# Attention pipeline: larger probability ring, value and sum matmuls in bursts of four key groups, and the projection, maxima and scratch settings re-timed to match

A Trainium2 kernel in raw Bass, reviewed for correctness before it was run.

## The reference

~~~python
import numpy as np
import jax
import jax.numpy as jnp
def _softmax(x, axis=-1):
    return jax.nn.softmax(x, axis=axis)
def _gelu(x):
    return jax.nn.gelu(x, approximate=True)
def _silu(x):
    return jax.nn.silu(x)
def _sigmoid(x):
    return jax.nn.sigmoid(x)
def _layernorm(x, axis=-1, eps=1e-05):
    m = jnp.mean(x, axis=axis, keepdims=True)
    v = jnp.var(x, axis=axis, keepdims=True)
    return (x - m) / jnp.sqrt(v + eps)
def _scatter_add(tgt, idx, src, axis=0):
    return tgt.at[idx].add(src)
def _segment_sum(src, seg, n):
    return jax.ops.segment_sum(src, seg, n)
kernel_name = 'mk_seq_postln_d1_jaxref_r4_c802eb'
def setup_inputs(seed: int=0):
    np.random.seed(seed)
    _w = jnp.asarray
    def _L0_attn_setup():
        import jax, jax.numpy as jnp
        import numpy as np
        import math
        D_MODEL = 512
        NUM_HEADS = 16
        HEAD_DIM = D_MODEL // NUM_HEADS
        key = jax.random.key(seed)
        k_x, k_wqkv, k_bqkv, k_wo, k_bo = jax.random.split(key, 5)
        B, S = (2, 512)
        scale = 1.0 / math.sqrt(D_MODEL)
        return {'x': jax.random.normal(k_x, (B, S, D_MODEL), dtype=jnp.float32), 'w_qkv': jax.random.normal(k_wqkv, (3 * D_MODEL, D_MODEL), dtype=jnp.float32) * scale, 'b_qkv': jax.random.normal(k_bqkv, (3 * D_MODEL,), dtype=jnp.float32) * 0.01, 'w_out': jax.random.normal(k_wo, (D_MODEL, D_MODEL), dtype=jnp.float32) * scale, 'b_out': jax.random.normal(k_bo, (D_MODEL,), dtype=jnp.float32) * 0.01}
    _L0_attn_in = _L0_attn_setup()
    def _L0_ffn_setup():
        import jax, jax.numpy as jnp
        import numpy as np
        @jax.custom_vjp
        def ste_sign(x):
            return jnp.sign(x)
        def _ste_fwd(x):
            return (jnp.sign(x), None)
        def _ste_bwd(_, g):
            return (g,)
        ste_sign.defvjp(_ste_fwd, _ste_bwd)
        D_MODEL = 512
        D_HIDDEN = 2048
        key = jax.random.key(seed)
        k_x, k_up, k_dn = jax.random.split(key, 3)
        x = jax.random.normal(k_x, (2, 512, D_MODEL), dtype=jnp.float32)
        up_weight = jax.random.normal(k_up, (D_HIDDEN, D_MODEL), dtype=jnp.float32) * 0.02
        down_weight = jax.random.normal(k_dn, (D_MODEL, D_HIDDEN), dtype=jnp.float32) * 0.02
        up_scale = jnp.ones((D_HIDDEN,), dtype=jnp.float32)
        down_scale = jnp.ones((D_MODEL,), dtype=jnp.float32)
        output_scale = jnp.ones((1,), dtype=jnp.float32)
        return {'x': x, 'up_weight': up_weight, 'down_weight': down_weight, 'up_scale': up_scale, 'down_scale': down_scale, 'output_scale': output_scale}
    _L0_ffn_in = _L0_ffn_setup()
    _d = {'L0_attn_x': _L0_attn_in['x'], 'L0_attn_w_qkv': _L0_attn_in['w_qkv'], 'L0_attn_b_qkv': _L0_attn_in['b_qkv'], 'L0_attn_w_out': _L0_attn_in['w_out'], 'L0_attn_b_out': _L0_attn_in['b_out'], 'L0_ffn_up_weight': _L0_ffn_in['up_weight'], 'L0_ffn_down_weight': _L0_ffn_in['down_weight'], 'L0_ffn_up_scale': _L0_ffn_in['up_scale'], 'L0_ffn_down_scale': _L0_ffn_in['down_scale'], 'L0_ffn_output_scale': _L0_ffn_in['output_scale']}
    _x0 = _d['L0_attn_x']
    _d['L0_attn_x'] = jax.random.normal(jax.random.fold_in(jax.random.key(seed), 1), (2, 1024, 512), dtype=_x0.dtype)
    del _x0
    return _d
def reference(L0_attn_x, L0_attn_w_qkv, L0_attn_b_qkv, L0_attn_w_out, L0_attn_b_out, L0_ffn_up_weight, L0_ffn_down_weight, L0_ffn_up_scale, L0_ffn_down_scale, L0_ffn_output_scale):
    def _L0_attn_ref(x, w_qkv, b_qkv, w_out, b_out):
        import jax, jax.numpy as jnp
        import numpy as np
        import math
        D_MODEL = 512
        NUM_HEADS = 16
        HEAD_DIM = D_MODEL // NUM_HEADS
        B, S, D = x.shape
        H, Hd = (NUM_HEADS, HEAD_DIM)
        qkv = jnp.einsum('bsd,ed->bse', x, w_qkv) + b_qkv
        qkv = qkv.reshape(B, S, 3, H, Hd)
        q = jnp.transpose(qkv[:, :, 0], (0, 2, 1, 3))
        k = jnp.transpose(qkv[:, :, 1], (0, 2, 1, 3))
        v = jnp.transpose(qkv[:, :, 2], (0, 2, 1, 3))
        scores = jnp.einsum('bhqd,bhkd->bhqk', q, k) / math.sqrt(Hd)
        causal = jnp.triu(jnp.full((S, S), -jnp.inf, dtype=scores.dtype), k=1)
        scores = scores + causal[None, None]
        attn = jax.nn.softmax(scores, axis=-1)
        out = jnp.einsum('bhqk,bhkd->bhqd', attn, v)
        out = jnp.transpose(out, (0, 2, 1, 3)).reshape(B, S, D)
        return jnp.einsum('bsd,ed->bse', out, w_out) + b_out
    def _L0_ffn_ref(x, up_weight, down_weight, up_scale, down_scale, output_scale):
        import jax, jax.numpy as jnp
        import numpy as np
        @jax.custom_vjp
        def ste_sign(x):
            return jnp.sign(x)
        def _ste_fwd(x):
            return (jnp.sign(x), None)
        def _ste_bwd(_, g):
            return (g,)
        ste_sign.defvjp(_ste_fwd, _ste_bwd)
        D_MODEL = 512
        D_HIDDEN = 2048
        up_w = ste_sign(up_weight)
        down_w = ste_sign(down_weight)
        hidden = jnp.einsum('bsd,hd->bsh', x, up_w) * up_scale
        hidden = jax.nn.relu(hidden)
        out = jnp.einsum('bsh,dh->bsd', hidden, down_w) * down_scale
        return out * output_scale
    x = L0_attn_x
    x = _layernorm(x + _L0_attn_ref(x, L0_attn_w_qkv, L0_attn_b_qkv, L0_attn_w_out, L0_attn_b_out), axis=-1)
    x = _layernorm(x + _L0_ffn_ref(x, L0_ffn_up_weight, L0_ffn_down_weight, L0_ffn_up_scale, L0_ffn_down_scale, L0_ffn_output_scale), axis=-1)
    return x
_drawn_inputs = setup_inputs
def setup_inputs(seed=0):
    import zlib
    import numpy as np
    out = dict(_drawn_inputs(seed))
    spreads = {'L0_ffn_up_scale': (1.0, 0.2), 'L0_ffn_down_scale': (1.0, 0.2)}
    factors = {'L0_attn_b_qkv': 6.112, 'L0_attn_b_out': 6.961}
    for name, (base, spread) in spreads.items():
        noise = np.random.default_rng([zlib.crc32(name.encode()), seed]).standard_normal(out[name].shape)
        drawn = base * np.exp(spread * noise) if base else spread * noise
        out[name] = jnp.asarray(drawn.astype(out[name].dtype))
    for name, factor in factors.items():
        out[name] = (out[name] * factor).astype(out[name].dtype)
    return out
~~~

## The kernel before

This version passed the check below.

Parts that the change does not touch are left out, as marked.

~~~python
import numpy as np
import concourse.bass as bass
from concourse import mybir
from contextlib import ExitStack
FP32 = mybir.dt.float32
FP32R = mybir.dt.float32r
BF16 = mybir.dt.bfloat16
ALU = mybir.AluOpType
ACT = mybir.ActivationFunctionType
AXIS_X = mybir.AxisListType.X
P = 128
BATCH, SEQ, D, HEADS, FF = 2, 1024, 512, 16, 2048
HD = D // HEADS
TOKENS = BATCH * SEQ
DC = D // P
GROUPS = D // P
GH = P // HD
HALF = 512
QT = SEQ // P
STEPS = BATCH * GROUPS
SCALE = float(HD) ** -0.5
NEG = -3.0e38
EPS = 1e-5
PIECES = [(f, j, h) for f in range(2) for j in range(4 * (f + 1)) for h in range(GH)]
NP = len(PIECES)
RING = 14
DIAG = [n for n, (f, j, h) in enumerate(PIECES) if j >= 4 * f]
ND = len(DIAG)
PAIRED = [13, 13, 19.6, 19.6, 28, 28, 36, 36, 44, 44, 52, 52]
PAIRED_NORM = [19.7, 19.71, 19.72, 19.73, 52.05, 52.06, 52.07, 52.08]
ALONE = [[11.2, 13.5, 15.7, 18.3, 24, 28, 31.5, 36, 39.5, 43, 46.5, 50.3],
         [10, 12.4, 15, 17.5, 24, 28, 31.5, 35, 38.5, 42.5, 46, 48.6]]
ALONE_NORM = [[18.4, 18.41, 18.42, 18.43, 50.4, 50.41, 50.42, 50.43],
              [17.6, 17.61, 17.62, 17.63, 48.7, 48.71, 48.72, 48.73]]
MAXIMA = ([11.5 + 0.5 * u for u in range(3)] + [13.4 + 0.48 * u for u in range(13)]
          + [26.3 + 0.6 * u for u in range(3)] + [28.4 + 0.53 * u for u in range(14)] + [37.5 + 0.66 * u for u in range(15)])
BLOCK = [(1, 2, 0.5, 0.98, 13.05, 15.8, 18.5), (1, 3, 13.3, 0.5, 19.65, 22.4, 24.8),
         (2, 0, 20.5, 1.2, 34.4, 37.2, 40), (2, 1, 36.3, 0.6, 44.05, 46.8, 49.2)]
LAST_BLOCK = [(1, 2, 4.2, 0.48, 9.9, 12.5, 14.9), (1, 3, 11.9, 0.45, 17.1, 19.9, 22.2)]
FIRST_ADD, LAST_ADD = 4, 8
NA = 3 * GH
ADDING = STEPS - 2
UNITS = [(h, i, c) for f in range(2) for c in range(f + 1) for h in range(GH) for i in range(4 * f, 4 * f + 4)]
NU = len(UNITS)
NU0 = 4 * GH
NU1 = 33
NB = 4
PROJ = [(0, 0), (1, 0), (0, 1), (1, 1)]
PARTS = [(0, 0), (1, 0), (0, 1)]
VT = TOKENS // P
VSTAGE = 3
NJOBS = 18
CH = TOKENS // HALF
TT = HALF // P
HM = FF // P
FIRST_UP = NP * STEPS + 0.5
def wait(eng, sem, value):
    if value > 0:
        eng.wait_ge(sem, value)
def piece_cols(n):
    f, j, _ = PIECES[n]
    lo = max(HALF * f, P * j)
    return lo, HALF * (f + 1) - lo, lo - HALF * f
def plan():
    todo = []
    def put(slot, what, s=0, n=0):
        todo.append((slot, len(todo), (what, s, n)))
    for n in range(8):
        put(-200, "x", 0, n)
    for c in range(DC):
        put(-200, "w_low", 0, c)
    for k in range(NB):
        for m in range(12):
            put(-190 + 10 * k, "proj", 0, 12 * k + m)
        put(-190 + 10 * k, "full", 0, k)
        put(-190 + 10 * k, "high", 0, k)
        put(-190 + 10 * k, "keep", 0, k)
        if k > 0:
            put(-190 + 10 * k, "stack", 0, k - 1)
        if k == 1:
            for c in range(DC):
                put(-179, "wv", 0, c)
    put(-155, "stack", 0, NB - 1)
    for n in range(8):
        put(-178 if n < DC else -168, "load_x", 1, n)
        put(-136 + 2 * n, "x", 1, n)
    put(-153, "load_w", 1)
    put(-119, "ones", 0)
    lone = 4
    for j in range(VT):
        for q in range(4):
            at = -150 + 4 * j + q
            put(at, "v", j, q)
            if j >= lone:
                u = 4 * (j - lone) + q
                put(at, "max", 0, u)
                if u == NU1 - 1:
                    put(at, "shift", 0, 0)
        put(at, "vout", j)
    for k, at in enumerate((-114, -106)):
        for m in range(12):
            put(at + 0.3 * m, "proj", 1, 12 * k + m)
        put(at + 5, "full", 1, k)
        put(at + 5, "high", 1, k)
        put(at + 6.5, "keep", 1, k)
        put((-104.5, -97)[k], "stack", 1, k)
    put(-104, "v_rows", 0)
    put(-1, "ones", 1)
    put(0.9, "row_max", 0, 1)
    put(1.2, "shift", 0, 1)
    for s in range(STEPS):
        t = NP * s
        for n in range(NP):
            put(t + n, "score", s, n)
        paired = s < STEPS - 2
        for g, at in enumerate(PAIRED if paired else ALONE[s % 2]):
            put(t + at, "pv", s, g)
            if g < FIRST_ADD or g >= LAST_ADD or s >= ADDING:
                put(t + at, "sum", s, g)
        if s < ADDING:
            for a in range(NA):
                put(t + 21.7 + 1.3 * a, "add", s, a)
            put(t + 43.9, "sum_added", s)
        for q, at in enumerate(PAIRED_NORM if paired else ALONE_NORM[s % 2]):
            put(t + at, "norm", s, q)
            if q % 4 == 3:
                put(t + at + 4.9, "store", s, q // 4)
        if s + 1 < STEPS:
            for u, at in enumerate(MAXIMA):
                put(t + at, "max", s + 1, u)
            put(t + 36.02, "shift", s + 1, 0)
            put(t + 47.2, "row_max", s + 1, 1)
            put(t + (51.9 if s + 2 < STEPS else 48.2), "shift", s + 1, 1)
            put(t + 17, "v_rows", s + 1)
        for ahead, k, at, each, evict, keep, fill in BLOCK if s < STEPS - 2 else LAST_BLOCK:
            if s + ahead < STEPS:
                for m in range(12):
                    put(t + at + each * m, "proj", s + ahead, 12 * k + m)
                put(t + evict, "full", s + ahead, k)
                put(t + evict + 0.05, "high", s + ahead, k)
                put(t + keep, "keep", s + ahead, k)
                put(t + fill, "stack", s + ahead, k)
    for g in range(1, GROUPS):
        at = NP * (2 * g - 2) + 19.5
        put(at, "w_high", g)
        for c in range(DC):
            put(at, "w_low", g, c)
        if g + 1 < GROUPS:
            put(at + 6.5, "load_w", g + 1)
    late = NP * (STEPS - 2)
    put(late + 30.5, "consts")
    signs = [late + 23, late + 25.5] + [late + 29 + 4.6 * k for k in range(4)] + [late + 50.2 + 4.5 * k for k in range(4)]
    signs += [late + 88, late + 92] + [FIRST_UP + 1, FIRST_UP + 3] + [FIRST_UP + 7 + 2 * k for k in range(4)]
    for k, at in enumerate(signs):
        put(late + 17.2 if k < 2 else signs[k - 2] + (3 if k < 4 else 0.5), "job", 0, k)
        put(at, "sign", 0, k)
    last = NP * (STEPS - 1)
    put(late + 30, "fetch", 0)
    put(late + 31, "fetch_x", 0)
    put(last + 12, "fetch", 1)
    for i in range(4):
        put(late + 38 + 2 * i, "split", 0, i)
        put(late + 46.5 + 1.3 * i, "bias", 0, i)
        for m in range(12):
            put(last + 0.5 + 5.2 * i + 0.42 * m, "attn", 0, 12 * i + m)
        put(last + 5.8 + 5.2 * i, "y", 0, i)
        put(last + 23 + i, "norm1", 0, i)
        put(last + 26 + 2.5 * i, "turn", 0, i)
    put(last + 22.5, "std1", 0)
    for i in range(CH):
        t = FIRST_UP + 16 * i
        for m in range(HM):
            put(t + m, "up", i, m)
            if i < CH - 1 or m < HM - 2:
                put(t + m + 2.5, "down", i, m)
        if i == CH - 1:
            for q in range(TT):
                put(t + 17, "finish", i, q)
        for q in range(TT):
            put(t + 17.55, "z", i, q)
            put(t + 18.6 + q, "ln2", i, q)
            put(t + 19.5 + q, "out", i, q)
        if i + 1 < CH:
            if i:
                put(t - 4, "fetch", i + 1)
            put(t + 0.5, "fetch_x", i + 1)
            for q in range(TT):
                put(t + 2.2 + 0.7 * q, "split", i + 1, q)
                put(t + 3 + q, "bias", i + 1, q)
                for m in range(12):
                    put(t + 5.2 + 2 * q, "attn", i + 1, 12 * q + m)
                put(t + 6 + 2 * q, "y", i + 1, q)
                put(t + 6.7 + 2 * q, "ln1", i + 1, q)
                put(t + 7.4 + 2 * q, "turn", i + 1, q)
    return [x for _, _, x in sorted(todo)]
def build(nc, x_rows, x_cols, w_qk, w_v, b_qk, b_v, w_out, b_out, up_w, down_w, up_s, down_s, out_s, out):
    top = ExitStack()
    with top:
        def sem(name):
            return top.enter_context(nc.semaphore(name))
        def sb(ctx, name, shape, dt, side=None):
            return ctx.enter_context(nc.sbuf_tensor(name, shape, dt, side=side))
        def pb(name):
            return top.enter_context(nc.psum_tensor(name, [P, HALF], FP32))
        heads_dram = nc.dram_tensor("heads_t", [GROUPS, P, TOKENS], FP32, kind="Internal").ap()
        qk_dram = nc.dram_tensor("qk_parts", [2, NB, P, 2, HALF], FP32, kind="Internal").ap()
        v_dram = nc.dram_tensor("v_all", [GROUPS, BATCH, P, QT, P], FP32, kind="Internal").ap()
        s_const = sem("consts_ready")
        s_x = [sem(f"x_loaded{i}") for i in range(RING)]
        s_xh = sem("x_high_ready")
        s_xl = [sem("x_low_ready_dve"), sem("x_low_ready_pool")]
# ... lines 212 to 297 left out
        stack = [stack0, stack1]
        probs = sb(left, "probs", [P, RING, HALF], FP32)
        added = sb(left, "added", [P, GH, HALF], FP32)
        v_rows = sb(left, "v_rows", [P, 2, QT, P], FP32)
# ... lines 302 to 348 left out
        def proj_bank(s, k):
            return ps_score[0] if s == 0 and k % 2 or s == 1 and k == 0 else ps_proj
        def down_at(m):
            return HM - 2 - m + 2 * (m % 2)
        def heads_in(s):
            return heads_raw if s else h1_even
        def score_bank(s, n):
            return (ps_score + [ps_proj, ps_unit[2]])[n % 4] if s == STEPS - 1 else ps_score[n % 2]
        def hidden_used(eng, steps):
            if steps > 0 and steps % HM:
# ... lines 359 to 361 left out
        def x_piece(b, n):
            f, c = n // DC, n % DC
            p = 8 * b + n
            return c, b * SEQ + f * HALF, p, probs[:, p % RING, :]
        todo = plan()
        block = top.enter_context(nc.Block())
        @block.sync
        def _(sp):
            def load_x(b, n):
                c, t0, p, dst = x_piece(b, n)
                if p >= RING:
                    sp.wait_ge(s_xh, p - RING + 1)
                    sp.wait_ge(s_xl[0], p - RING + 1)
                sp.dma_start(dst, x_cols[c * P:(c + 1) * P, t0:t0 + HALF]).then_inc(s_x[p % RING], 16)
            def load_w(g):
                if g:
# ... lines 378 to 388 left out
            for what, s, n in todo:
# ... lines 390 to 404 left out
                if what == "stack":
# ... lines 406 to 412 left out
                    wait(sp, s_score, NP * (s - 2) + (16, 32, NP, NP)[n])
                    for quad, part in enumerate(((0, 0, 1), (0, 1, 0))[t]):
                        sp.dma_start(stack[s % 2][quad * HD:(quad + 1) * HD, 1 - t, f, :, :].bitcast(FP32),
                                     qk_dram[s % 2, n, :, part, :].rearrange("(h d) q -> d h q", d=HD)
# ... lines 417 to 433 left out
                if what == "job":
# ... lines 435 to 439 left out
                    if n < 2:
                        src = w_out[:, n * 2 * HALF:(n + 1) * 2 * HALF]
                    else:
                        src = (up_w, down_w)[(n - 2) // 8][(n - 2) % 8 // 2, :, (n % 2) * 2 * HALF:(n % 2 + 1) * 2 * HALF]
                    sp.dma_start(raw[:, n % 2, :], src).then_inc(s_raw[n % 2], 16)
# ... lines 445 to 467 left out
        def _(pool):
# ... lines 469 to 478 left out
            for what, s, n in todo:
# ... lines 480 to 507 left out
                if what == "score" and n in DIAG:
                    pool.wait_ge(s_exp, NP * s + n + 1)
                    tile = probs[:, (NP * s + n) % RING, 0:P]
                    nc.gpsimd.affine_select(out=tile, in_=tile, compare_op=ALU.is_ge, fill=0.0, base=0,
                                            pattern=[[1, P]], channel_multiplier=-1).then_inc(s_mask, 1)
                if what == "add":
# ... lines 514 to 516 left out
                    if n < GH:
                        wait(pool, s_used, GH * s - GH + h + 1)
                        other = probs[:, (k - GH) % RING, :]
                    else:
                        pool.wait_ge(s_add, NA * s + n - GH + 1)
                        other = added[:, h, :]
                    nc.gpsimd.tensor_tensor(added[:, h, :], other, probs[:, k % RING, :], ALU.add).then_inc(s_add, 1)
                if what == "sign" and n < 2:
                    pool.wait_ge(s_sign, n + 1)
                    nc.gpsimd.tensor_tensor(wo[1][:, 2 * n:2 * n + 2, :].rearrange("p c e -> p (c e)"), raw[:, n, :],
                                            wo[0][:, 2 * n:2 * n + 2, :].rearrange("p c e -> p (c e)").bitcast(FP32),
                                            ALU.subtract).then_inc(s_wol, 1)
                if what == "ln2" and s == CH - 1:
                    pool.wait_ge(s_z, TT * s + n + 1)
                    pool.wait_ge(s_h1, TT * s + n + 1)
                    nc.gpsimd.tensor_tensor(z_sb[:, n, :], z_sb[:, n, :], h1[s % 2][:, n, :], ALU.add).then_inc(s_zr, 1)
                if what == "bias":
                    if s == 0 and n == 0:
                        pool.wait_ge(s_c2, 64)
                    pool.wait_ge(s_xt[n], 16 * (s + 1))
                    nc.gpsimd.tensor_tensor(x_tile[:, n, :], x_tile[:, n, :], b_out_sb[:, :],
                                            ALU.add).then_inc(s_xb, 1)
                if what == "up":
                    pool.wait_ge(s_hdh, HM * s + n + 1)
                    hidden_used(pool, HM * s + n - 2)
                    nc.gpsimd.tensor_tensor(hid[1][:, (HM * s + n) % 3, :], hid_raw[:, n % 2, :],
                                            hid[0][:, (HM * s + n) % 3, :].bitcast(FP32), ALU.subtract).then_inc(s_hdl, 1)
        @block.scalar
        def _(act):
            for n in range(4):
                c, t0, p, dst = x_piece(0, n)
                act.dma_start(dst, x_cols[c * P:(c + 1) * P, t0:t0 + HALF]).then_inc(s_x[p], 16)
            for what, s, n in todo:
                if what == "x":
                    c, t0, p, src = x_piece(s, n)
                    act.wait_ge(s_x[p % RING], 16 * (p // RING + 1))
                    nc.scalar.activation(xs[0][:, c, t0:t0 + HALF], src, ACT.Copy).then_inc(s_xh, 1)
                if what == "vout":
                    act.wait_ge(s_ve, s + 1)
                    act.dma_start(v_dram[:, s // QT, :, s % QT, :].rearrange("g p e -> p g e"),
                                 v_stage[:, s % VSTAGE, :].rearrange("p (g e) -> p g e", g=GROUPS)).then_inc(s_vs[s % VSTAGE], 16)
                if what == "wv":
                    if n == 0:
                        act.wait_ge(s_wvd, 16)
                    nc.scalar.activation(wv[0][:, n, :], wv_raw[:, n, :], ACT.Copy).then_inc(s_wvh, 1)
                if what == "full":
                    if s == 0 and n == 0:
                        act.wait_ge(s_bias, 16)
                    act.wait_ge(s_proj, NB * s + n + 1)
                    wait(act, s_lo, NB * s + n)
                    nc.scalar.activation(qk_full[:, :], proj_bank(s, n)[:, :], ACT.Identity,
                                         bias=bias_sb[:, s // 2, PROJ[n][0]:PROJ[n][0] + 1])
                if what == "high":
                    k, t = NB * s + n, PROJ[n][0]
                    wait(act, s_keep[k % 2], 16 * (k // 2))
                    nc.scalar.activation(parts[:, k % 2, 0, :], proj_bank(s, n)[:, :],
                                         ACT.Identity, bias=bias_sb[:, s // 2, t:t + 1]).then_inc(s_qk, 1)
                if what == "shift":
                    wait(act, s_md[1 - n], 32 * (s + n))
                    act.wait_ge(s_mt, 2 * s + n + 1)
                    nc.scalar.activation(shift_h[:, :], ps_turn[n][0:NU0, 0:P], ACT.Copy,
                                         scale=-1.0).then_inc(s_mh, 1)
                if what == "score":
                    _, width, _ = piece_cols(n)
                    off = P if width == P else 0
                    if s == 0 and n == 0:
                        act.wait_ge(s_xl[0], 8)
                        act.wait_ge(s_xl[1], 8)
                    act.wait_ge(s_score, NP * s + n + 1)
                    wait(act, s_pv, NP * s + n - RING + 1)
                    k = n - RING - GH * FIRST_ADD
                    if s < ADDING and 0 <= k < GH * (LAST_ADD - FIRST_ADD):
                        act.wait_ge(s_add, NA * s + (k if k < GH else k - GH) + 1)
                    nc.scalar.activation(probs[:, (NP * s + n) % RING, 0:width], score_bank(s, n)[:, off:off + width],
                                         ACT.Exp, scale=SCALE).then_inc(s_exp, 1)
                if what == "sign":
                    act.wait_ge(s_raw[n % 2], 16 * (n // 2 + 1))
                    src = raw[:, n % 2, :]
                    if n < 2:
                        nc.scalar.activation(wo[0][:, 2 * n:2 * n + 2, :].rearrange("p c e -> p (c e)"), src,
                                             ACT.Copy).then_inc(s_sign, 1)
                    elif n < 10:
                        if n == 6:
                            act.wait_ge(s_score, NP * (STEPS - 1))
                        k = (n - 2) % 4
                        nc.scalar.activation(up_sb[(n - 2) // 4][:, 2 * k:2 * k + 2, :, :].rearrange("p m c e -> p (m c e)"),
                                             src, ACT.Sign).then_inc(s_sign, 1)
                    else:
                        if n == 14:
                            act.wait_ge(s_pv, NP * STEPS)
                            act.wait_ge(s_st[1], 16 * STEPS)
                        if n == 10:
                            for k in range(NB):
                                act.wait_ge(s_stack[k], 48 * STEPS)
                            act.wait_ge(s_lo, NB * STEPS)
                        nc.scalar.activation(down_sb[:, 2 * (17 - n):2 * (18 - n), :].rearrange("p m e -> p (m e)"),
                                             src, ACT.Sign).then_inc(s_sign, 1)
                if what == "split":
                    if n == 0:
                        act.wait_ge(s_hl, 16 * (s + 1))
                        wait(act, s_up, HM * (s - 1))
                        if s == 0:
                            act.wait_ge(s_proj, NB * STEPS)
                        if s == 1:
                            act.wait_ge(s_score, NP * STEPS)
                    nc.scalar.activation(turned[s % 2][0][:, n, :], heads_in(s)[:, n, :], ACT.Copy).then_inc(s_hh, 1)
                if what == "std1":
                    act.wait_ge(s_mom, TT)
                    nc.scalar.activation(std1[:, :], mom1[:, :, 1], ACT.Sqrt, bias=eps[:, :]).then_inc(s_sq1, TT)
                if what == "ln1":
                    act.wait_ge(s_mom, TT * s + n + 1)
                    nc.scalar.activation(std1[:, n:n + 1], mom1[:, n, 1:2], ACT.Sqrt, bias=eps[:, :]).then_inc(s_sq1, 1)
                if what == "turn":
                    act.wait_ge(s_tt, TT * s + n + 1)
                    nc.scalar.activation(turned[s % 2][0][:, :, n * P:(n + 1) * P],
                                         ps_turn2[:, :].rearrange("p (c q) -> p c q", c=DC),
                                         ACT.Copy).then_inc(s_th, 1)
                if what == "up":
                    if s == 0 and n == 0:
                        act.wait_ge(s_c2, 64)
                        act.wait_ge(s_score, NP * STEPS)
                    act.wait_ge(s_up, HM * s + n + 1)
                    wait(act, s_hdl, HM * s + n - 1)
                    nc.scalar.activation(hid_raw[:, n % 2, :], ps_up[n % 2][:, :], ACT.Relu,
                                         scale=up_scale[:, n:n + 1]).then_inc(s_hr, 1)
                if what == "out":
                    act.wait_ge(s_mom2, TT * s + n + 1)
                    nc.scalar.activation(std2[:, n % 2:n % 2 + 1], mom2[:, n % 2, 1:2], ACT.Sqrt, bias=eps[:, :]).then_inc(s_sq2, 1)
        @block.vector
        def _(dve):
            dve.wait_ge(s_wd, 16)
            nc.vector.tensor_copy(ws[0][:, :, :, :], w_raw[:, :, :, :]).then_inc(s_wh, 1)
            bn = 0
            rs = 0
            for what, s, n in todo:
                if what == "x" and s == 0:
                    c, t0, p, src = x_piece(0, n)
                    dve.wait_ge(s_xh, p + 1)
                    nc.vector.tensor_tensor(xs[1][:, c, t0:t0 + HALF], src, xs[0][:, c, t0:t0 + HALF].bitcast(FP32),
                                            ALU.subtract).then_inc(s_xl[0], 1)
                if what == "vout":
                    if s == 0:
                        dve.wait_ge(s_bv, 16)
                    dve.wait_ge(s_vp, s + 1)
                    wait(dve, s_vs[s % VSTAGE], 16 * (s // VSTAGE))
                    nc.vector.tensor_tensor(v_stage[:, s % VSTAGE, :], v_bank[s % 3][:, :], v_bias,
                                            ALU.add).then_inc(s_ve, 1)
                if what == "w_high":
                    dve.wait_ge(s_wd, 16 * (s + 1))
                    dve.wait_ge(s_proj, 2 * NB * s)
                    nc.vector.tensor_copy(ws[0][:, :, :, :], w_raw[:, :, :, :]).then_inc(s_wh, 1)
                if what == "max":
                    if s == 0 and n == 0:
                        dve.wait_ge(s_const, 7)
                    h, i, c = UNITS[n]
                    col = i // 4 * NU0 + h * 4 + i % 4
                    if n == 0 or n == NU0:
                        wait(dve, s_mt, 2 * s + n // NU0 - 1)
                    dve.wait_ge(s_unit, NU * s + n + 1)
                    if c == i // 4:
                        width = P * (i % 4 + 1)
                        nc.vector.tensor_tensor_reduce(ps_unit[n % 3][:, 0:width], ps_unit[n % 3][:, 0:width],
                                                       causal[:, HALF - width:], 1.0, NEG, ALU.add, ALU.max,
                                                       maxes[:, 0, col:col + 1]).then_inc(s_max, 1)
                    else:
                        nc.vector.tensor_reduce(maxes[:, 1, col:col + 1], ps_unit[n % 3][:, :], AXIS_X,
                                                ALU.max).then_inc(s_max, 1)
                if what == "row_max":
                    dve.wait_ge(s_max, NU * (s + 1))
# ... lines 686 to 693 left out
                if what == "norm":
                    f, q = n // 4, n % 4
                    cols = slice(q * P, (q + 1) * P)
                    dve.wait_ge(s_pv, NP * s + (NP if f else 4 * GH))
                    if q == 0:
                        wait(dve, s_norm, QT * s + n)
# ... lines 700 to 777 left out
        def _(pe):
            for what, s, n in todo:
                if what == "proj":
                    k, m = n // 12, n % 12
                    t, f = PROJ[k]
                    (wp, xp), c = PARTS[m // DC if m < DC or s == 0 else 3 - m // DC], m % DC
                    b, g = s % 2, s // 2
                    t0 = b * SEQ + f * HALF
# ... lines 786 to 818 left out
                if what == "max":
                    h, i, c = UNITS[n]
                    width = P * (i % 4 + 1) if c == i // 4 else HALF
                    f = i // 4
                    if n == 0 or n == NU0:
# ... lines 824 to 833 left out
                if what == "shift":
                    if s == 0 and n == 0:
                        pe.wait_ge(s_const, 7)
                    if n == 0:
                        pe.wait_ge(s_max, NU * s + NU1 - 2)
                    else:
                        pe.wait_ge(s_mc, s + 1)
                    nc.tensor.transpose(ps_turn[n][0:NU0, 0:P], row_max[:, :] if n else maxes[:, 0, 0:NU0],
                                        ident[:, :]).then_inc(s_mt, 1)
                if what == "score":
                    f, j, h = PIECES[n]
                    lo, width, _ = piece_cols(n)
                    off = P if width == P else 0
                    if n == 0:
                        pe.wait_ge(s_md[0], 32 * (s + 1))
# ... lines 849 to 863 left out
                    nc.tensor.matmul(score_bank(s, n)[:, 0:width + off],
                                     stack[s % 2][0:98, 0, j // 4, h, j % 4 * P:(j % 4 + 1) * P],
                                     stack[s % 2][0:98, 1, f, h, lo - off - HALF * f:lo + width - HALF * f],
                                     start=True, stop=True).then_inc(s_score, 1)
                if what == "sum_added":
                    for h in range(GH):
                        rows = slice(h * HD, (h + 1) * HD)
                        pe.wait_ge(s_add, NA * s + NA - GH + h + 1)
                        nc.tensor.matmul(ps_sum[rows, :], ones[:, :], added[:, h, :], start=True, stop=False,
                                         tile_position=(0, h * HD)).then_inc(s_used, 1)
                if what in ("pv", "sum"):
                    f, j, _ = PIECES[GH * n]
                    _, width, at = piece_cols(GH * n)
                    if what == "pv" and j == 0:
                        wait(pe, s_norm, QT * s + 4 * f)
                        if f == 0:
                            pe.wait_ge(s_vl[s % 2], 16 * (s // 2 + 1))
                    for h in range(GH):
                        k = GH * n + h
                        rows = slice(h * HD, (h + 1) * HD)
                        tile = probs[:, (NP * s + k) % RING, 0:width]
                        args = dict(start=(j == 0), stop=(j == 4 * f + 3), tile_position=(0, h * HD))
                        if what == "sum":
                            nc.tensor.matmul(ps_sum[rows, at:at + width], ones[:, :], tile, **args).then_inc(s_pv, 1)
                            continue
                        if k in DIAG:
                            pe.wait_ge(s_mask, ND * s + DIAG.index(k) + 1)
                        else:
                            pe.wait_ge(s_exp, NP * s + k + 1)
                        mm = nc.tensor.matmul(ps_heads[rows, at:at + width], v_rows[:, s % 2, j, rows], tile, **args)
                        if s < ADDING and FIRST_ADD <= n < LAST_ADD:
                            mm.then_inc(s_pv, 1)
# ... lines 896 to 904 left out
                    if m == 0:
                        wait(pe, s_y, TT * s + i - (s == 0))
                    mm = nc.tensor.matmul(ps_attn[s > 0][i % 2][:, :], turned[s % 2][xp][:, c, i * P:(i + 1) * P], wo[wp][:, c, :],
                                          start=(m == 0), stop=(m == 11))
                    if m == 11:
                        mm.then_inc(s_at, 1)
                if what == "turn":
                    pe.wait_ge(s_h1, TT * s + n + 1)
                    wait(pe, s_tl, TT * s + n)
                    if s == 0 and n == 0:
                        pe.wait_ge(s_max, NU * STEPS)
                    for c in range(DC):
                        mm = nc.tensor.transpose(ps_turn2[:, c * P:(c + 1) * P], h1[s % 2][:, n, c * P:(c + 1) * P],
                                                 ident[:, :])
                    mm.then_inc(s_tt, 1)
                if what == "up":
                    if n == 0:
                        pe.wait_ge(s_tl, TT * (s + 1))
                        if s == 0:
                            pe.wait_ge(s_exp, NP * STEPS - 1)
                    if s == 0 and n == 1:
                        pe.wait_ge(s_exp, NP * STEPS)
                    if s == 0:
                        pe.wait_ge(s_sign, 3 + n // 2)
                    wait(pe, s_hr, HM * s + n - 1)
                    for m in range(2 * DC):
                        mm = nc.tensor.matmul(ps_up[n % 2][:, :], up_sb[n // 8][:, n % 8, m % DC, :],
                                              turned[s % 2][m // DC][:, m % DC, :],
                                              start=(m == 0), stop=(m == 2 * DC - 1))
                    mm.then_inc(s_up, 1)
                if what == "down":
                    if s == 0:
                        pe.wait_ge(s_sign, 11 + n // 2)
                    pe.wait_ge(s_hdl, HM * s + n + 1)
                    if s == 0 and n == 0:
                        pe.wait_ge(s_exp, NP * STEPS)
                    for i in range(TT):
                        if s == 0 and n == 0 and i == 2:
                            pe.wait_ge(s_norm, QT * STEPS)
                        if n == 0:
                            wait(pe, s_z, TT * (s - 1) + i + 1)
                        for part in range(2):
                            mm = nc.tensor.matmul(ps_down[i][:, :], hid[part][:, (HM * s + n) % 3, i * P:(i + 1) * P],
                                                  down_sb[:, down_at(n), :], start=(n == 0 and part == 0),
                                                  stop=(n == HM - 1 and part == 1))
                        if n == HM - 1 and i < TT - 1:
                            mm.then_inc(s_dt, 1)
                    if n == HM - 1:
                        mm.then_inc(s_dt, 1)
                    else:
                        mm.then_inc(s_dn, 1)
                if what == "finish":
                    for m in (HM - 2, HM - 1):
                        pe.wait_ge(s_hdl, HM * s + m + 1)
                        for part in range(2):
                            mm = nc.tensor.matmul(ps_down[n][:, :], hid[part][:, (HM * s + m) % 3, n * P:(n + 1) * P],
                                                  down_sb[:, down_at(m), :], start=False, stop=(m == HM - 1 and part == 1))
                    mm.then_inc(s_dt, 1)
def kernel(L0_attn_x, L0_attn_w_qkv, L0_attn_b_qkv, L0_attn_w_out, L0_attn_b_out, L0_ffn_up_weight,
           L0_ffn_down_weight, L0_ffn_up_scale, L0_ffn_down_scale, L0_ffn_output_scale):
    import concourse.bacc as bacc
    from concourse.bass_utils import run_bass_kernel_spmd
    x = np.asarray(L0_attn_x).reshape(TOKENS, D)
    w_qkv = np.asarray(L0_attn_w_qkv).reshape(3, D, D)
    arrays = {
        "x_rows": x,
        "x_cols": x.T,
        "w_qk": w_qkv[:2].reshape(2, GROUPS, P, DC, P).transpose(1, 4, 3, 0, 2),
        "w_v": w_qkv[2].reshape(D, DC, P).transpose(2, 1, 0),
        "b_qk": np.asarray(L0_attn_b_qkv).reshape(3, GROUPS, P)[:2].transpose(2, 1, 0),
        "b_v": np.asarray(L0_attn_b_qkv).reshape(3, D)[2],
        "w_out": np.asarray(L0_attn_w_out).reshape(D, DC, P).transpose(2, 1, 0).reshape(P, DC * D),
        "b_out": np.asarray(L0_attn_b_out),
        "up_w": np.asarray(L0_ffn_up_weight).reshape(4, 4, P, DC, P).transpose(0, 4, 1, 3, 2).reshape(4, P, 4 * HALF),
        "down_w": np.asarray(L0_ffn_down_weight).reshape(D, 4, 4, P).transpose(1, 3, 2, 0).reshape(4, P, 4 * HALF),
        "up_s": np.asarray(L0_ffn_up_scale).reshape(HM, P).T,
        "down_s": np.asarray(L0_ffn_down_scale),
        "out_s": np.asarray(L0_ffn_output_scale),
    }
    arrays = {name: np.ascontiguousarray(a) for name, a in arrays.items()}
    nc = bacc.Bacc("TRN2", target_bir_lowering=False, num_devices=1)
    nc.disable_value_cache = True
    args = [nc.dram_tensor(name, a.shape, FP32, kind="ExternalInput").ap() for name, a in arrays.items()]
    out = nc.dram_tensor("out", (TOKENS, D), FP32, kind="ExternalOutput").ap()
    build(nc, *args, out)
    got = run_bass_kernel_spmd(nc, [arrays], core_ids=[0])
    return got.results[0]["out"].reshape(BATCH, SEQ, D)
~~~

## The change

The ring of exponentiated score tiles grows from 14 to 20 slots, so the tensor engine can run the value and row-sum matmuls of four key groups in one burst instead of two. Projection blocks, row-maximum units and the folded-sum matmul move to new slots in the plan, so that evictions on the scalar engine fall into the bursts. The added ring space is paid for by a smaller dynamic DMA scratch, and the wait that guards the down-weight overlay moves by one chunk to follow the new layout.

~~~diff
--- before.py
+++ after.py
@@ -22,21 +22,20 @@
 NEG = -3.0e38
 EPS = 1e-5
 PIECES = [(f, j, h) for f in range(2) for j in range(4 * (f + 1)) for h in range(GH)]
 NP = len(PIECES)
-RING = 14
+RING = 20
 DIAG = [n for n, (f, j, h) in enumerate(PIECES) if j >= 4 * f]
 ND = len(DIAG)
-PAIRED = [13, 13, 19.6, 19.6, 28, 28, 36, 36, 44, 44, 52, 52]
-PAIRED_NORM = [19.7, 19.71, 19.72, 19.73, 52.05, 52.06, 52.07, 52.08]
+FOURS = [19.6] * 4 + [36] * 4 + [52] * 4
+FOURS_NORM = [19.7, 19.71, 19.72, 19.73, 52.05, 52.06, 52.07, 52.08]
 ALONE = [[11.2, 13.5, 15.7, 18.3, 24, 28, 31.5, 36, 39.5, 43, 46.5, 50.3],
          [10, 12.4, 15, 17.5, 24, 28, 31.5, 35, 38.5, 42.5, 46, 48.6]]
 ALONE_NORM = [[18.4, 18.41, 18.42, 18.43, 50.4, 50.41, 50.42, 50.43],
               [17.6, 17.61, 17.62, 17.63, 48.7, 48.71, 48.72, 48.73]]
-MAXIMA = ([11.5 + 0.5 * u for u in range(3)] + [13.4 + 0.48 * u for u in range(13)]
-          + [26.3 + 0.6 * u for u in range(3)] + [28.4 + 0.53 * u for u in range(14)] + [37.5 + 0.66 * u for u in range(15)])
-BLOCK = [(1, 2, 0.5, 0.98, 13.05, 15.8, 18.5), (1, 3, 13.3, 0.5, 19.65, 22.4, 24.8),
-         (2, 0, 20.5, 1.2, 34.4, 37.2, 40), (2, 1, 36.3, 0.6, 44.05, 46.8, 49.2)]
+MAXIMA = [10.2 + 0.57 * u for u in range(16)] + [25.6 + 0.66 * u for u in range(32)]
+BLOCK = [(1, 2, 0.5, 0.75, 9.7, 12.5, 15), (1, 3, 10.2, 0.77, 19.65, 22.4, 24.8),
+         (2, 0, 21, 1.2, 36.05, 38.8, 41.3), (2, 1, 38.3, 1.1, 52.1, 54.9, 57.4)]
 LAST_BLOCK = [(1, 2, 4.2, 0.48, 9.9, 12.5, 14.9), (1, 3, 11.9, 0.45, 17.1, 19.9, 22.2)]
 FIRST_ADD, LAST_ADD = 4, 8
 NA = 3 * GH
 ADDING = STEPS - 2
@@ -111,18 +110,18 @@
     for s in range(STEPS):
         t = NP * s
         for n in range(NP):
             put(t + n, "score", s, n)
-        paired = s < STEPS - 2
-        for g, at in enumerate(PAIRED if paired else ALONE[s % 2]):
+        fours = s < STEPS - 2
+        for g, at in enumerate(FOURS if fours else ALONE[s % 2]):
             put(t + at, "pv", s, g)
             if g < FIRST_ADD or g >= LAST_ADD or s >= ADDING:
                 put(t + at, "sum", s, g)
         if s < ADDING:
             for a in range(NA):
                 put(t + 21.7 + 1.3 * a, "add", s, a)
-            put(t + 43.9, "sum_added", s)
-        for q, at in enumerate(PAIRED_NORM if paired else ALONE_NORM[s % 2]):
+            put(t + 51.9, "sum_added", s)
+        for q, at in enumerate(FOURS_NORM if fours else ALONE_NORM[s % 2]):
             put(t + at, "norm", s, q)
             if q % 4 == 3:
                 put(t + at + 4.9, "store", s, q // 4)
         if s + 1 < STEPS:
@@ -601,9 +600,9 @@
                         k = (n - 2) % 4
                         nc.scalar.activation(up_sb[(n - 2) // 4][:, 2 * k:2 * k + 2, :, :].rearrange("p m c e -> p (m c e)"),
                                              src, ACT.Sign).then_inc(s_sign, 1)
                     else:
-                        if n == 14:
+                        if n == 15:
                             act.wait_ge(s_pv, NP * STEPS)
                             act.wait_ge(s_st[1], 16 * STEPS)
                         if n == 10:
                             for k in range(NB):
@@ -981,9 +980,9 @@
         "down_s": np.asarray(L0_ffn_down_scale),
         "out_s": np.asarray(L0_ffn_output_scale),
     }
     arrays = {name: np.ascontiguousarray(a) for name, a in arrays.items()}
-    nc = bacc.Bacc("TRN2", target_bir_lowering=False, num_devices=1)
+    nc = bacc.Bacc("TRN2", target_bir_lowering=False, num_devices=1, dynamic_dma_scratch_size=1024)
     nc.disable_value_cache = True
     args = [nc.dram_tensor(name, a.shape, FP32, kind="ExternalInput").ap() for name, a in arrays.items()]
     out = nc.dram_tensor("out", (TOKENS, D), FP32, kind="ExternalOutput").ap()
     build(nc, *args, out)
~~~

## The check

The check is the build for the chip, then a run in the instruction-level simulator with its race detector on. The run must end, and the outputs must be finite and agree with the reference within bounds. The ways it can end:

A. it passes
B. a data race: two accesses to the same memory (SBUF, PSUM or DRAM) that nothing orders, a PSUM bank conflict among them
C. a semaphore race: a wait that different increments can meet, or an increment or clear that is not ordered with a wait and can change what the wait sees
D. deadlock or hang: instructions wait on each other for ever, whether the build finds the cycle, the simulator stops, or the run times out
E. NaN or inf turns up in an output or on the way
F. wrong values: finite, but they differ from the reference by more than the check allows
G. a read of memory that was never written or still holds another tile's data, or an access out of bounds
H. the build refuses the kernel: no space, an operand or instruction that the hardware rules do not allow, or a check of the builder such as low-precision accumulation
I. the chip stops the program with an error

## The review, before the run

**Ring occupancy: safe on the `s_pv` side.** Bursts sit at 19.6, 36 and 52.
- At 19.6, pieces 0..19 are live. At 36, pieces 16..35 are live, and score 36 is queued just before the burst. At 52, pieces 32..47 plus four of the next step are live, which makes exactly 20.
- Exp 36 needs `s_pv` ≥ 17. Score 38 should need its bank back from exp 36, and it follows the burst, so this is no cycle.
- `pv` and `sum` at one slot keep insertion order, so `s_pv` still counts pieces in order.

**Ring reuse against the Pool adds: doubtful.** Groups 4..7 (pieces 16..31) raise `s_pv` at the `ps_heads` matmul. Pool also reads those tiles in `add`, so `s_pv` alone does not free them. The second guard on ACT is `k = n - RING - GH * FIRST_ADD` with `0 <= k < 16`.
- With RING = 14, k = n − 30, and n = 30..45 covers all 16 tiles.
- With RING = 20, k = n − 36, and n stops at 47, so k reaches only 11. The last wait asks for eight adds of the step.
- Adds 8..11 read pieces 28..31, in ring slots 8..11. The writers of those slots are exps 0..3 of step s+1, since 48 % 20 = 8. There k is negative and no `s_add` wait is made.

Other orderings from add 8 to exp (s+1, 0):
- `sum_added` waits for all adds but moved from 43.9 to 51.9, behind scores 0..3 of the next step.
- Masks 32..47 are consumed only by the burst at 52.
- If Pool makes the low part, as the separate `qk_full` copy suggests, ACT's next `s_lo` wait after the adds is at 52.1.
- Score (s+1, 0) waits on `s_md[0]`, whose transfer is planned at 36.02. Nothing visible makes that transfer wait for the adds.

So a Pool read and an ACT write of the same slot are unordered from step 0 to step 1. Elapsed time probably separates them, but no semaphore does.

**Projection bank: also broken.** For s ≥ 2, `proj_bank` is always `ps_proj`.
- Block (2, 1) runs at 38.3 + 1.1m, so m = 10 and 11 fall at 49.3 and 50.4, with eviction at 52.1.
- Block (1, 2) of the next loop pass targets the same step and starts at 48 + 0.5 = 48.5, before those two matmuls.
- Its first matmul must wait for the previous block's eviction. That eviction needs `s_proj` from m = 11, which lies behind it in the same PE queue. PE then stops.
- Without such a wait, two accumulation groups would mix in one bank.
- The old plan ended this block at 42.9 and evicted it at 44.05, so it had no overlap.

**Which comes first.** Score (1, 0) is at slot 48, ahead of the stuck matmul at 48.5. Exp (1, 0) can therefore still run and write slot 8 while add 8 of step 0 is unordered with it. A detector that checks each access reports the race before the simulator runs dry. A detector that reports only at the end would show the hang instead.

**Checked and found safe.**
- Shift 0 at 36.02 now precedes unit 32 (36.16). It still follows unit 30 and precedes unit 33, which fits its `NU1 - 2` wait.
- Step s+1's first maxima at 10.2 follow the stack fill at 57.4 − 48 = 9.4.
- `added` reuse is held by `s_used`, and `ps_sum` restart by the `s_norm` wait at group 4.
- The 16 input pieces now fit the ring without wrapping.
- Capacity: the ring adds 12 KiB per partition. If the scratch was the usual 16 KiB, 15 KiB is returned.
- The overlay shift from `n == 14` to `n == 15` is plausible but depends on layout lines not shown.

The least trusted place is ACT's `s_add` guard, with the projection table close behind.

A 2%, B 51%, C 1%, D 38%, E 1%, F 2%, G 2%, H 3%, I 0%.

Forecast: B

## The result

The version failed with a data race.

~~~text
RaceCondition: Single-core race (core 0)
WRITE(probs) without proper synchronization with prior op READ(probs) which is Pool instruction #68, but this WRITE is only synchronized with Pool instructions through #66.
Prior Instruction I-747 :  PL TensorTensor wait:S[probs_added]>=5 out=[dt.float32@added_set:[[2048, 128], [1, 512]]] in=[dt.float32@added_set:[[2048, 128], [1, 512]], dt.float32@probs_set+4096:[[10240, 128], [1, 512]]] op=AluOpType.add  update:S[probs_added]++1
Current Instruction I-1983 : ACT Activation wait:S[probs_used]>=29 out=[dt.float32@probs_set+4096:[[10240, 128], [1, 512]]] in=[dt.float32@ps_score0_set:[[512, 128], [1, 512]], 0, 0.1767766952966369, 0] func=ActivationFunctionType.Exp  update:S[probs_ready]++1
~~~

## The repair

A later version passed the same check. Against the failing version:

~~~diff
--- before.py
+++ after.py
@@ -27,19 +27,19 @@
 DIAG = [n for n, (f, j, h) in enumerate(PIECES) if j >= 4 * f]
 ND = len(DIAG)
 FOURS = [19.6] * 4 + [36] * 4 + [52] * 4
 FOURS_NORM = [19.7, 19.71, 19.72, 19.73, 52.05, 52.06, 52.07, 52.08]
 ALONE = [[11.2, 13.5, 15.7, 18.3, 24, 28, 31.5, 36, 39.5, 43, 46.5, 50.3],
          [10, 12.4, 15, 17.5, 24, 28, 31.5, 35, 38.5, 42.5, 46, 48.6]]
 ALONE_NORM = [[18.4, 18.41, 18.42, 18.43, 50.4, 50.41, 50.42, 50.43],
               [17.6, 17.61, 17.62, 17.63, 48.7, 48.71, 48.72, 48.73]]
 MAXIMA = [10.2 + 0.57 * u for u in range(16)] + [25.6 + 0.66 * u for u in range(32)]
-BLOCK = [(1, 2, 0.5, 0.75, 9.7, 12.5, 15), (1, 3, 10.2, 0.77, 19.65, 22.4, 24.8),
+BLOCK = [(1, 2, 4.3, 0.5, 10.15, 13, 15.5), (1, 3, 10.7, 0.74, 19.65, 22.4, 24.8),
          (2, 0, 21, 1.2, 36.05, 38.8, 41.3), (2, 1, 38.3, 1.1, 52.1, 54.9, 57.4)]
 LAST_BLOCK = [(1, 2, 4.2, 0.48, 9.9, 12.5, 14.9), (1, 3, 11.9, 0.45, 17.1, 19.9, 22.2)]
 FIRST_ADD, LAST_ADD = 4, 8
 NA = 3 * GH
 ADDING = STEPS - 2
 UNITS = [(h, i, c) for f in range(2) for c in range(f + 1) for h in range(GH) for i in range(4 * f, 4 * f + 4)]
 NU = len(UNITS)
 NU0 = 4 * GH
 NU1 = 33
@@ -577,21 +577,21 @@
                                          scale=-1.0).then_inc(s_mh, 1)
                 if what == "score":
                     _, width, _ = piece_cols(n)
                     off = P if width == P else 0
                     if s == 0 and n == 0:
                         act.wait_ge(s_xl[0], 8)
                         act.wait_ge(s_xl[1], 8)
                     act.wait_ge(s_score, NP * s + n + 1)
                     wait(act, s_pv, NP * s + n - RING + 1)
-                    k = n - RING - GH * FIRST_ADD
-                    if s < ADDING and 0 <= k < GH * (LAST_ADD - FIRST_ADD):
-                        act.wait_ge(s_add, NA * s + (k if k < GH else k - GH) + 1)
+                    s0, k = (NP * s + n - RING) // NP, (n - RING) % NP - GH * FIRST_ADD
+                    if 0 <= s0 < ADDING and 0 <= k < GH * (LAST_ADD - FIRST_ADD):
+                        act.wait_ge(s_add, NA * s0 + (k if k < GH else k - GH) + 1)
                     nc.scalar.activation(probs[:, (NP * s + n) % RING, 0:width], score_bank(s, n)[:, off:off + width],
                                          ACT.Exp, scale=SCALE).then_inc(s_exp, 1)
                 if what == "sign":
                     act.wait_ge(s_raw[n % 2], 16 * (n // 2 + 1))
                     src = raw[:, n % 2, :]
                     if n < 2:
                         nc.scalar.activation(wo[0][:, 2 * n:2 * n + 2, :].rearrange("p c e -> p (c e)"), src,
                                              ACT.Copy).then_inc(s_sign, 1)
                     elif n < 10:
~~~

## Which parts matter

Each of these was run through the same check:

- only the part of the repair at lines 36 to 36 (from `BLOCK = [(1, 2, 0.5, 0.75, 9.7, 12.5, 15), (1, 3, 10.2, 0.77, 19.65, 2`) of the failing version: failed with a data race, as before
- only the part of the repair at lines 586 to 588 (from `k = n - RING - GH * FIRST_ADD`) of the failing version: deadlocked ("DeadlockException: Deadlock detected! / simulate(): machine quiescent with 53 timeline(s) still parked — deadlock: /   core 0 I-168: parked on SemWait { wait: SyncWait { sync_type: semaphore, id: 153, ant_name: Some("shift_high_ready"), wait_mode: sem_ge_imm, wait_value: Some(4), wait_reg: None }, receive_overhead_ns: 0 }")

## Why

**The race.** The second guard on ACT's exp is `k = n - RING - GH * FIRST_ADD`, used only if `s < ADDING and 0 <= k < GH * (LAST_ADD - FIRST_ADD)`. It is meant to hold back the writer of any ring slot whose old tile a Pool `add` still reads. It takes the old tile to lie in the same step as the writer.

- With RING = 14, k = n − 30, so n = 30..45 covers all 16 added tiles (pieces 16..31).
- With RING = 20, k = n − 36. Since n ends at 47, k ends at 11, and the last wait of a step asks for eight adds.
- Pieces 28..31 have their slots rewritten by exps 0..3 of the next step. There k is −36..−33, so no `s_add` wait is made.

**The message, counted out.**
- The ACT wait `S[probs_used]>=29` is `NP * s + n - RING + 1` = 29, so `NP * s + n` = 48: exp 0 of step 1. Its slot is 48 % 20 = 8, and 8 × 512 is the printed offset 4096.
- The Pool wait `S[probs_added]>=5` is `NA * s + n - GH + 1` = 5, so it is add 8 of step 0. It reads piece 28, and 28 % 20 = 8.
- ACT's last `s_add` wait in step 0 covered add 7. The plan puts add 7 at 30.8, mask 32 at 32 and add 8 at 32.1. That fits "through #66" against "#68", if no Pool line left out falls between them.

The `s_pv` wait does not help. For groups 4..7 it counts the `ps_heads` matmul, and Pool is a second reader of the same tile.

**The second fault.** For s ≥ 2, `proj_bank` is always `ps_proj`. On PE, pass 1's entry `(1, 2, 0.5, 0.75, ...)` starts block 2 of step 2 at slot 48.5. Block 1 of step 2, from pass 0's `(2, 1, 38.3, 1.1, ...)`, has its last two matmuls at 49.3 and 50.4.

So the waiter (block 2's first matmul) stands ahead of the holder (block 1's last matmul) in PE's one queue. The waiter needs block 1 evicted. ACT evicts it at 52.1, and only after `s_proj` from the matmul at 50.4.

PE's transpose for shift (1, 1), at 51.9, is also behind the stuck matmul. ACT's fourth shift then never runs. That agrees with the instruction parked on `shift_high_ready` at 4, if that is `s_mh`.

**What the runs of parts show.**
- The BLOCK line alone leaves the race, so it has no part in the reported failure.
- The guard alone removes the race, and the run then deadlocks. The second fault was already in the failing version, masked by the earlier race report.
- Score (1, 0), at slot 48, precedes the stuck matmul at 48.5, so exp (1, 0) could still be reached. Both parts are needed to pass.

**Why the repair cures it.** The new guard takes the step and index from the replaced tile: `s0, k = (NP * s + n - RING) // NP, (n - RING) % NP - GH * FIRST_ADD`. For exp (1, 0) this gives s0 = 0 and k = 12, hence a wait for nine adds, which includes add 8. Testing `s0` rather than `s` also covers the first exps of step ADDING. This is a real ordering, not a silenced report. The BLOCK line moves the next pass's first block to 48 + 4.3 = 52.3, after the eviction at 52.1.

The bursts, MAXIMA, `n == 15` and the smaller scratch all stay in the passing version. They are not faults under this check.

**Not settled.** PE's bank wait in `proj` lies in lines left out, so the semaphore it parks on is inferred. The old `sum_added` slot of 43.9 put PE's wait for all adds ahead of score (1, 0). Putting it back might order this pair indirectly (not run). No run on a chip shows whether the exp ever overtook the add in time.

## On a chip

The race could do harm: the Trainium skill's big-picture page says engines run in parallel, synchronise only through semaphores, and that unsynchronised access to the same memory is a real hazard. A Pool add delayed past the exp would read the next step's tile and spoil the row sums, though add 8 is planned about 16 slots earlier, so it may seldom or never happen (not run on a chip). By the code, the projection order would also stop PE on a chip, if the left-out bank wait is as inferred.

## The review in hindsight

The forecast was right, and the review named the exact pair. The deciding step was to put RING = 20 into the guard and follow the range of k to its end: "n stops at 47, so k reaches only 11". It then asked who rewrites the uncovered slots and found exps 0..3 of the next step through 48 % 20 = 8.

It also went through indirect routes one by one: `sum_added`, the masks, `s_lo` and `s_md[0]`, the last two only as far as the printed lines allowed. That is what made a missing wait into a likely unordered pair.

Its second finding, the overlap of projection blocks at 48.5 and 50.4, was borne out by the runs: the guard alone deadlocked, and the guard with the BLOCK line passed. The choice of letter rested on seeing that score (1, 0) at slot 48 stands ahead of the stuck matmul, and the run bore that out. One point was loose: ACT also waits on `s_lo` at 36.05, just after add 11 at 36, but by the plan that wait counts the low part of the block evicted at 19.65, ahead of add 8, so the conclusion stands.

## What to carry to other kernels

When a ring grows, recompute every guard that derives the replaced tile from the writer's index, and take both the step and the position from the global index minus the ring size. A range test on the local index silently drops the tiles whose replacement falls into the next trip. A slot with two readers on different engines needs an ordering from each of them. When plan slots move, lay the end of one trip's block beside the start of the next trip's block that shares its bank: here that overlap was a deadlock hidden behind the race.
